# A change to a kernel

A Trainium2 kernel in Tile for eight cores. Each change is traced through the code before it is run; then its result is given, and at the end why.

## The inputs

From the reference program:

~~~python
kernel_name = 'mk_seq_postln_d1_jaxref_r4_1a6f00'
~~~

The reference program's inputs, by name, type and shape, before any split over the cores:

~~~text
L0_attn_hidden_states: bfloat16 [8, 512, 256]
L0_attn_Wq: bfloat16 [256, 256]
L0_attn_Wk: bfloat16 [256, 256]
L0_attn_fc1_w: bfloat16 [16, 1]
L0_attn_fc1_b: bfloat16 [16]
L0_attn_fc2_w: bfloat16 [256, 16]
L0_attn_fc2_b: bfloat16 [256]
L0_ffn_P_w: bfloat16 [64, 256]
L0_ffn_U1: bfloat16 [12, 64]
L0_ffn_U2: bfloat16 [12, 64]
L0_ffn_U3: bfloat16 [12, 64]
L0_ffn_W1: bfloat16 [12, 256, 256]
L0_ffn_W2: bfloat16 [12, 256, 256]
L0_ffn_b2: bfloat16 [12, 256]
~~~

## The kernel

This version passes the check below.

~~~python
import math
import ml_dtypes
import numpy as np
import concourse.bass as bass
import concourse.tile as tile
from concourse import mybir
from concourse.libnrt import (
    PhysicalAddress,
    get_dma_mask_from_physical,
    logical_to_physical_core_id,
)
BF = mybir.dt.bfloat16
F32 = mybir.dt.float32
U32 = mybir.dt.uint32
ALU = mybir.AluOpType
ACT = mybir.ActivationFunctionType
ET = mybir.EngineType
CORES = ("core_a", "core_b", "hbm")
NE = 12
KS = 3
ND = 32
def input_shard_spec():
    return {"L0_attn_hidden_states": (CORES, None, None)}
def _consts():
    bf = ml_dtypes.bfloat16
    p = np.arange(128)
    ident = np.eye(128, dtype=np.float32)
    cm = np.eye(256, dtype=np.float32) - 1.0 / 256.0
    cm = cm.reshape(2, 128, 256).transpose(1, 0, 2).reshape(128, 512)
    mask = np.where(p[None, :] > p[:, None], -1e30, 0.0).astype(np.float32)
    iota = np.tile(np.arange(NE, dtype=np.float32) / 64.0, (128, 2))
    mats = np.concatenate([ident, mask, cm, iota], axis=1).astype(bf)
    inv_freq = (np.float32(32.0) ** (-np.arange(0, 256, 2, dtype=np.float32) / np.float32(256))).astype(np.float32)
    ang = (np.arange(512, dtype=np.float32)[None, :] * inv_freq[:, None]).astype(np.float32)
    rope = np.concatenate([np.cos(ang), np.sin(ang)], axis=1).astype(bf)
    return mats, rope
def kernel(tc, ins, outs):
    nc = tc.nc
    out = outs[0]
    g = {k.replace("L0_attn_", "").replace("L0_ffn_", ""): v[(slice(None),) * len(v.shape)]
         for k, v in ins.items()}
    x = g["hidden_states"].flatten_outer_dims()
    mats_np, rope_np = _consts()
    mats_d = nc.inline_tensor(mats_np, name="mats")
    rope_d = nc.inline_tensor(rope_np, name="ropetab")
    with (
        tc.sbuf_pool(name="cst", bufs=1) as cst,
        tc.psum_pool(name="pmm", bufs=3) as pmm,
        tc.psum_pool(name="pacc", bufs=1) as pacc,
        tc.psum_pool(name="pwarm", bufs=1) as pwarm,
        tc.manual_schedule(),
    ):
        def sb(shape, dt, name):
            return cst.tile(shape, dt, name=name)
        def bank(name):
            return pmm.tile([128, 512], F32, name=name, tag="mm")
        def abank(k, name, shape=(128, 512), dt=F32):
            return pacc.tile(list(shape), dt, name=name, tag="a%d" % k)
        mm = nc.tensor.matmul
        xt = sb([128, 2, 512], BF, "xt")
        wqkt = sb([128, 2, 2, 256], BF, "wqkt")
        wt = [sb([128, 2, NE * 256], BF, "wt%d" % li) for li in range(2)]
        mats = sb([128, 792], BF, "mats_sb")
        rope = sb([128, 2, 512], BF, "rope_sb")
        wb = sb([128, 2, 17], BF, "wb")
        fc2n = sb([128, 2, 49], BF, "fc2n")
        u_sb = sb([36, 64], BF, "u_sb")
        pw = sb([64, 256], BF, "pw")
        b2 = sb([36, 256], BF, "b2sb")
        warm = sb([128, 512], BF, "warm")
        nc.vector.memset(warm[:], 0.0)
        nc.vector.memset(wb[:, 0], 0.0)
        nc.vector.memset(wb[:, 1], 1.0)
        nc.vector.memset(fc2n[:], 0.0)
        nc.vector.memset(b2[:], 0.0)
        nc.sync.dma_start_transpose(out=xt[:], in_=x[:, :])
        nc.sync.dma_start_transpose(out=wqkt[:, 0], in_=g["Wq"][:, :])
        nc.sync.dma_start_transpose(out=wqkt[:, 1], in_=g["Wk"][:, :])
        for li in range(2):
            w_flat = g["W%d" % (li + 1)].flatten_outer_dims()
            for r0 in range(0, NE * 256, 1536):
                nc.sync.dma_start_transpose(out=wt[li][:, :, r0:r0 + 1536], in_=w_flat[r0:r0 + 1536, :])
        with nc.allow_non_contiguous_dma(reason="tiny columns"):
            nc.scalar.dma_start(out=mats[:], in_=mats_d[:, :])
            for k in range(3):
                nc.scalar.dma_start(out=u_sb[k * 12:(k + 1) * 12, :], in_=g["U%d" % (k + 1)][:, :])
            nc.scalar.preload_act_table_set("natural_log_exp_and_others")
            nc.scalar.dma_start(out=rope[:], in_=rope_d[:, :].rearrange("p (a t) -> p a t", a=2))
            nc.gpsimd.dma_start(out=pw[:], in_=g["P_w"][:, :])
            nc.gpsimd.dma_start(out=fc2n[:, :, 0:16], in_=g["fc2_w"].rearrange("(c p) j -> p c j", p=128))
            nc.gpsimd.dma_start(
                out=fc2n[:, :, 16:17], in_=g["fc2_b"][:].rearrange("(c p o) -> p c o", p=128, o=1))
            nc.gpsimd.dma_start(out=wb[:, 0, 0:16], in_=g["fc1_w"].rearrange("j o -> o j").to_broadcast([128, 16]))
            nc.gpsimd.dma_start(out=wb[:, 1, 0:16], in_=g["fc1_b"][:].unsqueeze(0).to_broadcast([128, 16]))
            nc.gpsimd.dma_start(out=b2[24:36, :], in_=g["b2"][:, :])
        ident = mats[:, 0:128]
        maskn = mats[:, 128:256]
        cm = mats[:, 256:768].rearrange("p (c d) -> p c d", c=2)
        iota = mats[0:1, 768:792]
        ones1 = sb([128, 1], BF, "ones1")
        nc.vector.memset(ones1[:], 1.0)
        onesr = sb([128, 1], BF, "onesr")
        nc.vector.memset(onesr[:], 1.0)
        nc.vector.memset(onesr[0:ND, :], 0.0)
        ones256 = sb([128, 1], BF, "ones256")
        nc.vector.memset(ones256[:], 1.0 / 256.0)
        mhalf = sb([128, 4], F32, "mhalf")
        nc.vector.memset(mhalf[:], -0.5)
        lnc = sb([128, 3], F32, "lnc")
        nc.vector.memset(lnc[:, 0:1], 1e-5 * 2.0 ** -64)
        nc.vector.memset(lnc[:, 1:2], -32.0 * math.log(2.0))
        nc.vector.memset(lnc[:, 2:3], 32.0 * math.log(2.0))
        recv = [sb([128, 7, 256], BF, "recv%d" % i) for i in range(4)]
        wps = pwarm.tile([128, 512], F32, name="wps", tag="w")
        def busy(k, dst=None):
            dst = dst or wps
            for _ in range(k):
                mm(dst[:], lhsT=warm[:, 0:128], rhs=warm[:], start=True, stop=True)
        busy(9)
        pmean = sb([64, 1], F32, "pmean")
        pchi = sb([64, 256], BF, "pchi")
        pclo = sb([64, 256], BF, "pclo")
        nc.vector.reduce_sum(pmean[:], pw[:], axis=mybir.AxisListType.X)
        nc.vector.tensor_scalar_mul(pmean[:], pmean[:], 1.0 / 256.0)
        nc.vector.tensor_scalar(out=pchi[:], in0=pw[:], scalar1=pmean[:], scalar2=None, op0=ALU.subtract)
        nc.vector.scalar_tensor_tensor(out=pclo[:], in0=pw[:], scalar=pmean[:], in1=pchi[:],
                                       op0=ALU.subtract, op1=ALU.subtract)
        ut_ps = abank(0, "ut_ps", (128, 1024), BF)
        nc.tensor.transpose(ut_ps[0:64, 0:36], u_sb[:], mats[0:36, 0:36])
        ut = sb([64, 36], BF, "ut")
        nc.vector.tensor_copy(ut[:], ut_ps[0:64, 0:36])
        gps = abank(0, "g_ps")
        for c in range(2):
            for k, p_ in enumerate((pchi, pclo)):
                mm(gps[:, c * 36:(c + 1) * 36], lhsT=p_[:, c * 128:(c + 1) * 128], rhs=ut[:],
                   start=(c == 0 and k == 0), stop=(c == 1 and k == 1))
        ghi = sb([128, 2, 36], BF, "ghi")
        glo = sb([128, 2, 36], BF, "glo")
        gv = gps[:, 0:72].rearrange("p (c k) -> p c k", c=2)
        nc.vector.tensor_copy(ghi[:], gv)
        nc.vector.tensor_sub(glo[:], gv, ghi[:])
        nc.vector.tensor_copy(fc2n[:, :, 32:49], fc2n[:, :, 0:17])
        iotaf = sb([1, 24], F32, "iotaf")
        nc.vector.tensor_scalar_add(iotaf[:], iota, 512.0 - ND)
        GRP = ((0, 1), (1, 3))
        TS = [slice(i0 * 128, (i0 + T) * 128) for i0, T in GRP]
        NT = [T * 128 for _, T in GRP]
        rqk = sb([128, 2, 2, 512], BF, "rqk")
        o_sb = sb([128, 4], F32, "o_sb")
        qk = [sb([128, 2, 2, n], BF, "qk%d" % h) for h, n in enumerate(NT)]
        m1 = [sb([128, 4, n], BF, "m1%d" % h) for h, n in enumerate(NT)]
        m2 = [sb([128, 4, n], BF, "m2%d" % h) for h, n in enumerate(NT)]
        def qk_mm(h):
            n, ts = NT[h], TS[h]
            ps = None
            for oc in range(2):
                for a in range(2):
                    if h == 1:
                        ps = abank(3, "qk_ps") if oc + a == 0 else bank("qk_ps")
                    elif ps is None:
                        ps = abank(1, "qkA_ps")
                    k = 0 if h == 1 else oc * 2 + a
                    o = ps[:, k * n:(k + 1) * n]
                    for dc in range(2):
                        mm(o, lhsT=wqkt[:, a, dc, oc * 128:(oc + 1) * 128], rhs=xt[:, dc, ts],
                           start=(dc == 0), stop=(dc == 1))
                    if h == 1:
                        nc.scalar.copy(qk[h][:, oc, a], o)
            if h == 0:
                nc.scalar.copy(qk[h][:], ps[:].rearrange("p (b a t) -> p b a t", a=2, b=2))
        def rope_mul(h, b, k, eng):
            n, ts = NT[h], TS[h]
            s = slice(2 * b, 2 * b + 2)
            for m in ((m1, m2)[k],):
                eng.tensor_mul(m[h][:, s], qk[h][:, b], rope[:, k, ts].unsqueeze(1).to_broadcast([128, 2, n]))
        def rope_add(h):
            nc.vector.tensor_sub(rqk[:, 0, :, TS[h]], m1[h][:, 0:2], m2[h][:, 2:4])
            nc.vector.tensor_add(rqk[:, 1, :, TS[h]], m1[h][:, 2:4], m2[h][:, 0:2])
        def scores(i):
            ps = abank(3, "s_ps") if i == 3 else bank("s_ps")
            n = (i + 1) * 128
            for dh in range(2):
                mm(ps[:, 0:n], lhsT=rqk[:, dh, 0, i * 128:n], rhs=rqk[:, dh, 1, 0:n],
                   start=(dh == 0), stop=False)
            mm(ps[:, i * 128:n], lhsT=ident, rhs=maskn, start=False, stop=True)
            return ps
        def expsum(i, ps):
            n = (i + 1) * 128
            junk = cst.tile([128, 512], BF, name="junk", tag="junk", bufs=2)
            nc.scalar.activation(out=junk[:, 0:n], in_=ps[:, 0:n], func=ACT.Exp, scale=1.0 / 16.0,
                                 accum_out=o_sb[:, i:i + 1])
        qk_mm(0)
        qk_mm(1)
        V, P = nc.vector, nc.gpsimd
        for b in range(2):
            for k in range(2):
                rope_mul(0, b, k, V)
        rope_add(0)
        fps = abank(2, "f_ps")
        for c in range(2):
            mm(fps[0:49, 0:256], lhsT=fc2n[:, c, :], rhs=cm[:, c, :], start=(c == 0), stop=(c == 1))
        hps = abank(0, "h_ps")
        for c in range(2):
            for k, g_ in enumerate((ghi, glo)):
                mm(hps[0:49, 0:36], lhsT=fc2n[:, c, :], rhs=g_[:, c, :],
                   start=(c == 0 and k == 0), stop=(c == 1 and k == 1))
        s0 = scores(0)
        expsum(0, s0)
        busy(1)
        fhi = sb([49, 256], BF, "fhi")
        flo = sb([49, 256], BF, "flo")
        hhi = sb([49, 36], BF, "hhi")
        hlo = sb([49, 36], BF, "hlo")
        nc.scalar.copy(fhi[:], fps[0:49, 0:256])
        nc.vector.tensor_copy(hhi[:], hps[0:49, 0:36])
        nc.vector.tensor_sub(hlo[:], hps[0:49, 0:36], hhi[:])
        rope_mul(1, 0, 1, P)
        rope_mul(1, 0, 0, V)
        class R:
            pass
        rs_ = []
        uh = sb([128, 2, 512], BF, "uch")
        for h in range(2):
            r = R()
            T, n = GRP[h][1], NT[h]
            r.T, r.n, r.i0 = T, n, GRP[h][0]
            r.r32 = sb([128, T, 17], F32, "r32_%d" % h)
            r.rhl = sb([128, T, 49], BF, "rhl%d" % h)
            nc.gpsimd.memset(r.rhl[:], 0.0)
            r.rt = sb([49, n], BF, "rt%d" % h)
            r.sq = sb([128, 2, n], BF, "sq%d" % h)
            r.uh = uh[:, :, TS[h]]
            r.ve = sb([128, T], F32, "ve%d" % h)
            r.eps = sb([128, T], F32, "eps%d" % h)
            r.ln = sb([128, T], F32, "ln%d" % h)
            r.sc = sb([128, T, 3], F32, "sc%d" % h)
            r.rstd = r.sc[:, :, 0]
            G = 3 * T
            r.m8 = sb([128, G, 8], F32, "m8_%d" % h)
            r.dm = sb([128, G, 12], F32, "dm%d" % h)
            r.mk = sb([128, G, 12], BF, "mk%d" % h)
            r.ssum = sb([128, G], F32, "ssum%d" % h)
            r.cw = sb([128, T, 36], BF, "c_%d" % h)
            rs_.append(r)
        def z_x(h):
            r = rs_[h]
            r.zp = abank(1 + h, "z_ps%d" % h)
            for t in range(r.T):
                tk = slice((r.i0 + t) * 128, (r.i0 + t + 1) * 128)
                for c in range(2):
                    for k, g_ in enumerate((ghi, glo)):
                        mm(r.zp[:, t * 36:(t + 1) * 36], lhsT=xt[:, c, tk], rhs=g_[:, c, :],
                           start=(t == 0 and c == 0 and k == 0), stop=False)
        def uc_x(h):
            r = rs_[h]
            if h == 0:
                b = r.ucb = abank(0, "uc_ps0")
                r.uc = [b[:, 0:128], b[:, 128:256]]
            else:
                r.uc = [abank(k, "uc_ps%d" % (k + 1))[:, 0:r.n] for k in range(2)]
            for c in range(2):
                for dc in range(2):
                    mm(r.uc[c], lhsT=cm[:, dc, c * 128:(c + 1) * 128], rhs=xt[:, dc, TS[h]],
                       start=(dc == 0 and (h == 1 or c == 0)), stop=False)
        def hid(h, t):
            r = rs_[h]
            i = r.i0 + t
            nc.vector.scalar_tensor_tensor(out=r.r32[:, t], in0=wb[:, 0], scalar=o_sb[:, i:i + 1],
                                           in1=wb[:, 1], op0=ALU.mult, op1=ALU.add)
        def hid_hi(h):
            r = rs_[h]
            nc.vector.tensor_scalar_max(r.rhl[:, :, 0:17], r.r32[:], 0.0)
        def hid_lo(h):
            r = rs_[h]
            nc.vector.scalar_tensor_tensor(out=r.rhl[:, :, 32:49], in0=r.r32[:], scalar=0.0,
                                           in1=r.rhl[:, :, 0:17], op0=ALU.max, op1=ALU.subtract)
            r.tps = pmm.tile([128, 1024], BF, name="rt_ps", tag="mm")
            for t in range(r.T):
                nc.tensor.transpose(r.tps[0:49, t * 128:(t + 1) * 128], r.rhl[:, t], ident)
        def hid_copy(h):
            r = rs_[h]
            nc.scalar.copy(r.rt[:], r.tps[0:49, 0:r.n])
        def z_r(h):
            r = rs_[h]
            for k, h_ in enumerate((hhi, hlo)):
                for t in range(r.T):
                    mm(r.zp[:, t * 36:(t + 1) * 36], lhsT=r.rt[:, t * 128:(t + 1) * 128], rhs=h_[:],
                       start=False, stop=(k == 1 and t == r.T - 1))
        def uc_r(h):
            r = rs_[h]
            for c in range(2):
                cs = slice(c * 128, (c + 1) * 128)
                mm(r.uc[c], lhsT=fhi[:, cs], rhs=r.rt[:], start=False, stop=False)
                mm(r.uc[c], lhsT=flo[:, cs], rhs=r.rt[:], start=False, stop=(h == 1 or c == 1))
        def uc_copy(h):
            r = rs_[h]
            nc.scalar.copy(r.uh, r.ucb[:, 0:256].rearrange("p (c t) -> p c t", c=2))
            nc.scalar.activation(out=r.sq[:], in_=r.uh, func=ACT.Square)
        def uc_copy_act(h):
            r = rs_[h]
            for c in range(2):
                nc.scalar.copy(uh[:, c, TS[h]], r.uc[c])
        def square_dve(h):
            r = rs_[h]
            for c in range(2):
                nc.vector.tensor_mul(r.sq[:, c], uh[:, c, TS[h]], uh[:, c, TS[h]])
        def var(h):
            r = rs_[h]
            r.var = wps if h else abank(3, "var_ps")
            for t in range(r.T):
                for c in range(2):
                    mm(r.var[:, t:t + 1], lhsT=r.sq[:, c, t * 128:(t + 1) * 128], rhs=ones256[:],
                       start=(t == 0 and c == 0), stop=(t == r.T - 1 and c == 1))
        def rstd(h):
            r = rs_[h]
            if h == 1:
                nc.scalar.activation(out=r.ln[:], in_=r.var[:, 0:r.T], func=ACT.Ln, bias=lnc[:, 0:1],
                                     scale=2.0 ** -64)
                nc.scalar.activation(out=r.rstd, in_=r.ln[:], func=ACT.Exp, scale=-0.5, bias=lnc[:, 1:2])
                nc.scalar.activation(out=r.sc[:, :, 1:3], in_=r.ln[:].unsqueeze(2).to_broadcast([128, r.T, 2]),
                                     func=ACT.Exp, scale=0.5, bias=lnc[:, 2:3])
                return
            nc.vector.tensor_scalar_add(r.ve[:], r.var[:, 0:r.T], 1e-5)
            nc.gpsimd.tensor_tensor(out=r.rstd, in0=r.ve[:], in1=mhalf[:, 0:r.T], op=ALU.pow)
        def top3(h):
            r = rs_[h]
            G = 3 * r.T
            zv = r.zp[:, 0:36 * r.T].rearrange("p (s e) -> p s e", s=G)
            for s in range(G):
                nc.vector.max(out=r.m8[:, s, :], in_=r.zp[:, s * 12:(s + 1) * 12])
            nc.vector.tensor_tensor(out=r.mk[:], in0=zv, in1=r.m8[:, :, 2:3].to_broadcast([128, G, 12]),
                                    op=ALU.is_lt)
            nc.vector.tensor_sub(r.dm[:], zv, r.m8[:, :, 0:1].to_broadcast([128, G, 12]))
        def mask(h):
            r = rs_[h]
            nc.vector.scalar_tensor_tensor(out=r.dm[:], in0=r.mk[:], scalar=-1e30, in1=r.dm[:],
                                           op0=ALU.mult, op1=ALU.add)
        def scale_exp(h):
            r = rs_[h]
            if h == 0:
                nc.scalar.activation(out=r.dm[:], in_=r.dm[:], func=ACT.Exp, scale=r.sc[:, 0, 0:1])
                return
            dmt = r.dm[:].rearrange("p (t s) e -> p t (s e)", t=r.T)
            nc.vector.tensor_mul(dmt, dmt, r.rstd.unsqueeze(2).to_broadcast([128, r.T, 36]))
            nc.scalar.activation(out=r.dm[:], in_=r.dm[:], func=ACT.Exp)
        def std(h):
            r = rs_[h]
            nc.vector.tensor_mul(r.sc[:, :, 1:3], r.ve[:].unsqueeze(2).to_broadcast([128, r.T, 2]),
                                 r.sc[:, :, 0:1].to_broadcast([128, r.T, 2]))
            nc.vector.tensor_scalar_mul(r.eps[:], r.ve[:], 1e-5)
        def weights_steps(h):
            r = rs_[h]
            T = r.T
            sv = r.ssum[:].rearrange("p (t s) -> p t s", t=T)
            return [
                lambda: nc.vector.reduce_sum(r.ssum[:], r.dm[:], axis=mybir.AxisListType.X),
                lambda: nc.vector.reciprocal(r.ssum[:], r.ssum[:]),
                lambda: nc.vector.tensor_mul(sv, sv, r.sc[:]),
                lambda: nc.vector.tensor_mul(
                    r.cw[:].rearrange("p t (s e) -> p t s e", s=3),
                    r.dm[:].rearrange("p (t s) e -> p t s e", t=T),
                    sv.unsqueeze(3).to_broadcast([128, T, 3, 12])),
            ]
        key = sb([1, 24], F32, "key")
        k8 = sb([1, 2, 8], F32, "k8")
        pk = sb([1, 24], U32, "pk")
        def count():
            cps = bank("cnt_ps")
            for t in range(4):
                r, k = (rs_[1], 3 * (t - 1)) if t else (rs_[0], 0)
                mm(cps[0:1, 0:24], lhsT=(ones1 if t else onesr)[:],
                   rhs=r.mk[:, k:k + 2, :].rearrange("p s e -> p (s e)"), start=(t == 0), stop=(t == 3))
            return cps
        def rank_steps(cps):
            def idx_(k):
                return lambda: nc.vector.max_index(out=pk[:, k * KS:k * KS + 8], in_max=k8[:, k, :],
                                                   in_values=key[:, k * 12:(k + 1) * 12])
            def top_(k):
                return lambda: nc.vector.max(out=k8[:, k, :], in_=key[:, k * 12:(k + 1) * 12])
            return [
                lambda: nc.vector.tensor_sub(key[:], iotaf[:], cps[0:1, 0:24]),
                top_(0), top_(1), idx_(0), idx_(1),
                lambda: nc.vector.tensor_tensor(out=pk[:, 2 * KS:2 * KS + 1], in0=k8[:, 0, KS:KS + 1],
                                                in1=k8[:, 1, KS:KS + 1], op=ALU.max),
            ]
        why = "indices of the 12-wide maxima are below 12, and a count is at most 512 tokens"
        def load(n0, n1, engines, top):
            return nc.values_load_multi_w_load_instructions(
                pk[0:1, n0:n1], engines=engines, min_val=0, max_val=top,
                skip_runtime_bounds_check_because=why)[1]
        def cw_bcast(t, col):
            c = rs_[1].cw[:, t - 1, col] if t else rs_[0].cw[:, 0, col]
            return c.to_broadcast([128, 128])
        diag = [sb([ND, NE, ND], BF, "diag%d" % k) for k in range(2)]
        yTs = sb([128, 2, 512], BF, "yTs")
        onesD = sb([ND, 128], BF, "onesD")
        nc.gpsimd.memset(onesD[:], 1.0)
        nc.gpsimd.memset(yTs[:], 0.0)
        def diagD():
            sh = [ND, NE, ND]
            for k, eng in enumerate((nc.vector, nc.gpsimd)):
                eng.tensor_mul(diag[k][:], rs_[0].cw[0:ND, 0, k * NE:(k + 1) * NE].unsqueeze(2).to_broadcast(sh),
                               mats[0:ND, 0:ND].unsqueeze(1).to_broadcast(sh))
        def cbD(k, dst, copy):
            ps = bank("cbD_ps")
            mm(ps[:, 0:NE * ND], lhsT=onesD[:], rhs=diag[k][:].rearrange("p e t -> p (e t)"),
               start=True, stop=True)
            copy(dst[:], ps[:, 0:NE * ND].rearrange("p (e t) -> p e t", e=NE))
        def one(c):
            return slice(c, c + 1)
        cT = sb([36, 512], BF, "cT")
        def scaled(dst, src, cb, eng=None):
            sh = list(dst.shape)
            (eng or nc.vector).tensor_mul(dst, src.unsqueeze(1).to_broadcast(sh), cb.unsqueeze(2).to_broadcast(sh))
        def ffn1(acc, t, xe, ks, experts, first, last):
            for k, e in zip(ks, experts):
                for hc in range(2):
                    for dc in range(2):
                        w0 = e * 256 + hc * 128
                        lhs = wt[0][:, dc, w0:w0 + 128] if isinstance(e, int) else wt[0][:, dc, bass.ds(w0, 128)]
                        mm(acc[:, hc, t], lhsT=lhs, rhs=xe(k, dc),
                           start=(k == first and dc == 0 and hc == 0), stop=(k == last and dc == 1 and hc == 1))
        def residual(t, first=True):
            for c in range(2):
                mm(y[t][:, c * 128:(c + 1) * 128], lhsT=uh[:, c, t * 128:(t + 1) * 128], rhs=ident,
                   start=(first and c == 0), stop=False)
        def bias(t):
            mm(y[t], lhsT=cT[:, t * 128:(t + 1) * 128], rhs=b2[:], start=False, stop=False)
        def ffn2(t, ii):
            for k, e in enumerate(ii):
                for hc in range(2):
                    mm(y[t], lhsT=he[:, k, hc, t * 128:(t + 1) * 128], rhs=wt[1][:, hc, bass.ds(e * 256, 256)],
                       start=False, stop=(k == KS - 1 and hc == 1))
        lns = {}
        yns = []
        for i in range(4):
            lns[i] = (sb([128, 6], F32, "st%d" % i), sb([128, 2], F32, "mv%d" % i), sb([128, 2], F32, "rs%d" % i))
            yns.append(sb([128, 256], BF, "yn%d" % i))
        def eps_(i):
            return rs_[1].eps[:, i - 1:i] if i else rs_[0].eps[:]
        def ln2_stats(i, y):
            st, mv, rs = lns[i]
            nc.vector.bn_stats(out=st[:], in_=y)
            nc.vector.bn_aggr(out=mv[:], in_=st[:])
        def ln2_pow(i):
            _, mv, rs = lns[i]
            nc.gpsimd.tensor_add(rs[:, 1:2], mv[:, 1:2], eps_(i))
            nc.gpsimd.tensor_tensor(out=rs[:, 0:1], in0=rs[:, 1:2], in1=mhalf[:, 0:1], op=ALU.pow)
        def ln2_sqrt(i):
            _, mv, rs = lns[i]
            nc.scalar.activation(out=rs[:, 0:1], in_=mv[:, 1:2], func=ACT.Sqrt, bias=eps_(i))
        def ln2_apply(i, y, eng):
            _, mv, rs = lns[i]
            yn = yns[i]
            if i > 0:
                nc.vector.reciprocal(rs[:, 0:1], rs[:, 0:1])
            if eng is nc.scalar:
                nc.vector.tensor_scalar(out=rs[:, 1:2], in0=mv[:, 0:1], scalar1=rs[:, 0:1], scalar2=-1.0,
                                        op0=ALU.mult, op1=ALU.mult)
                nc.scalar.activation(out=yn[:], in_=y, func=ACT.Identity, scale=rs[:, 0:1], bias=rs[:, 1:2])
            else:
                nc.vector.tensor_scalar(out=yn[:], in0=y, scalar1=mv[:, 0:1], scalar2=rs[:, 0:1],
                                        op0=ALU.subtract, op1=ALU.mult)
        def exchange(yns):
            for arm in tc.SwitchCoreId([ET.Pool, ET.SP]):
                rank_ = arm.logical % 8
                base = arm.logical - rank_
                for i, yn in enumerate(yns):
                    rows = slice(i * 128, (i + 1) * 128)
                    if rank_ == 0:
                        nc.gpsimd.dma_start(out=out[0, rows, :], in_=yn[:])
                        cc.wait_entry_barrier(synchronizes=[recv[i][:]])
                        total = 0
                        for r in range(1, 8):
                            sp = logical_to_physical_core_id(base + r, arm.node_id_4)
                            total += get_dma_mask_from_physical(sp, arm.pa.phys).bit_count()
                        cc.wait_inc(cc.sems[i], total, acquire=[recv[i][:]])
                        nc.sync.dma_start(out=out[1:8, rows, :].rearrange("r p d -> p r d"), in_=recv[i][:])
                    else:
                        tp = logical_to_physical_core_id(base, arm.node_id_4)
                        pa = PhysicalAddress.from_phys(tp, node_id=arm.node_id_4)
                        cc.remote_dma(
                            recv[i][:, rank_ - 1, :], yn[:], remote_sem=cc.sems[i],
                            pid=pa.pnc, routing_id=pa.rid,
                            dma_engine_mask=get_dma_mask_from_physical(arm.pa.phys, tp))
        cbD1 = sb([128, NE, ND], BF, "cbD1")
        cbD2 = sb([128, NE, ND], BF, "cbD2")
        xeD = sb([128, NE, 2, ND], BF, "xeD")
        heD = sb([128, NE, 2, ND], BF, "heD")
        hTD = sb([128, 2, ND], BF, "hTD")
        cb1 = sb([128, KS + NE, 512], BF, "cb1")
        cb2 = sb([128, KS + NE, 512], BF, "cb2")
        xe = sb([128, KS + NE, 2, 512], BF, "xe")
        he = sb([128, KS + NE, 2, 512], BF, "he")
        hT = sb([128, 2, 512], BF, "hT")
        nc.gpsimd.memset(he[:, :, :, 0:ND], 0.0)
        z_x(0)
        uc_x(0)
        busy(3)
        hid(0, 0)
        rope_mul(1, 1, 0, V)
        hid_hi(0)
        hid_lo(0)
        hid_copy(0)
        rope_mul(1, 1, 1, V)
        nc.vector.tensor_sub(flo[:], fps[0:49, 0:256], fhi[:])
        z_x(1)
        z_r(0)
        uc_r(0)
        uc_copy(0)
        busy(2)
        rope_add(1)
        top3(0)
        mask(0)
        sps = [scores(1)]
        var(0)
        rstd(0)
        sps += [scores(2), scores(3)]
        expsum(1, sps[0])
        expsum(2, sps[1])
        scale_exp(0)
        expsum(3, sps[2])
        hid(1, 0)
        hid(1, 1)
        std(0)
        ws = weights_steps(0)
        for f in ws[:-1]:
            f()
        hid(1, 2)
        ws[-1]()
        uc_x(1)
        busy(1)
        hid_hi(1)
        hid_lo(1)
        diagD()
        hid_copy(1)
        cbD(0, cbD1, V.tensor_copy)
        cbD(1, cbD2, nc.scalar.copy)
        scaled(xeD[:], uh[:, :, 0:ND], cbD1[:], nc.gpsimd)
        accD = abank(2, "accD")[:, 0:2 * ND].rearrange("p (c t) -> p c t", c=2)
        def ffn1D(es):
            ffn1(accD, slice(0, ND), lambda k, dc: xeD[:, k, dc], es, es, 0, NE - 1)
        z_r(1)
        uc_r(1)
        r = rs_[1]
        for c in range(2):
            nc.scalar.activation(out=r.sq[:, c], in_=r.uc[c], func=ACT.Square)
        nc.scalar.copy(uh[:, 0, TS[1]], r.uc[0])
        busy(1)
        top3(1)
        var(1)
        cps = count()
        rstd(1)
        nc.scalar.copy(uh[:, 1, TS[1]], r.uc[1])
        ffn1D(range(NE))
        rk = rank_steps(cps)
        mask(1)
        for f in rk[:3]:
            f()
        scale_exp(1)
        for f in rk[3:]:
            f()
        nc.vector.tensor_scalar(out=r.eps[:], in0=r.var[:, 0:r.T], scalar1=1e-5, scalar2=1e-5,
                                op0=ALU.add, op1=ALU.mult)
        y = [pwarm.tile([128, 512], F32, name="y0", tag="w")[:, 0:256], abank(3, "y1")[:, 0:256]]
        accs = [abank(1, "acc0"), None]
        nc.scalar.preload_act_table_set("gelu_and_others")
        busy(1, accs[0])
        residual(0)
        residual(1)
        coll = tc.collective(replica_groups=[list(range(8))], shared_outs=[r_[:] for r_ in recv], sems=4)
        with coll as cc:
            idx = load(0, 2 * KS, [ET.PE], NE - 1)
            idx, idx2 = idx[:KS], idx[KS:]
            for f in weights_steps(1):
                f()
            more = load(2 * KS, 2 * KS + 1, [ET.PE, ET.Activation, ET.DVE], 1)[0]
            SEG = [slice(ND, 256), slice(256, 512)]
            def tk(t):
                return slice(t * 128, (t + 1) * 128)
            def tx(t):
                return slice(ND, 128) if t == 0 else tk(t)
            def av(h):
                n = SEG[h].stop - SEG[h].start
                return accs[h][:, 0:2 * n].rearrange("p (c t) -> p c t", c=2)
            def gelu(h):
                nc.scalar.activation(out=hT[:, :, SEG[h]], in_=av(h), func=ACT.Gelu)
            def f1(h, ks, es):
                t = SEG[h]
                ffn1(av(h), slice(0, t.stop - t.start), lambda k, dc: xe[:, k, dc, t], ks, es, ks[0], ks[-1])
            def cb_mm(ii, t, name):
                ps = bank(name)
                for k, i in enumerate(ii):
                    mm(ps[:, tk(k)], lhsT=cw_bcast(t, bass.ds(i, 1)), rhs=ident, start=True, stop=True)
                return ps
            def cb_copy(dst, t, ps):
                nc.scalar.copy(dst[:, 0:KS, tk(t)], ps[:, 0:KS * 128].rearrange("p (k t) -> p k t", k=KS))
            def xes(t, k0, k1):
                scaled(xe[:, k0:k1, :, t], uh[:, :, t], cb1[:, k0:k1, t])
            def hes(t, k0, k1):
                scaled(he[:, k0:k1, :, t], hT[:, :, t], cb2[:, k0:k1, t])
            def y_first(t):
                for c in range(2):
                    mm(y[t][0:ND, tk(c)], lhsT=yTs[:, c, 0:ND], rhs=ident, start=False, stop=False)
            def y_all(t, last):
                for c in range(2):
                    mm(y[t][:, tk(c)], lhsT=yTs[:, c, tk(t)], rhs=ident, start=False, stop=(last and c == 1))
            y0c = sb([128, 256], F32, "y0c")
            def first_stats():
                nc.vector.tensor_copy(y0c[:], y[0])
                nc.vector.bn_stats(out=lns[0][0][:], in_=y0c[:])
            idx2w = [i + 12 for i in idx2]
            ps = [cb_mm(idx, t, "cb1_ps") for t in range(3)]
            cb_copy(cb1, 0, ps[0])
            nc.scalar.activation(out=hTD[:], in_=accD, func=ACT.Gelu)
            xes(tx(0), 0, KS)
            cb_copy(cb1, 1, ps[1])
            xes(tx(1), 0, KS)
            scaled(heD[:], hTD[:], cbD2[:])
            cb_copy(cb1, 2, ps[2])
            xes(tx(2), 0, KS)
            cb_copy(cb2, 0, cb_mm(idx2w, 0, "cb2_ps"))
            ps = cb_mm(idx, 3, "cb1_ps")
            ctp = pmm.tile([128, 1024], BF, name="cT_ps", tag="mm")
            for t in range(4):
                nc.tensor.transpose(ctp[0:36, tk(t)], (rs_[1].cw[:, t - 1] if t else rs_[0].cw[:, 0]), ident)
            cb_copy(cb1, 3, ps)
            xes(tx(3), 0, KS)
            nc.scalar.copy(cT[:], ctp[0:36, 0:512])
            f1(0, range(KS), idx)
            gelu(0)
            hes(tx(0), 0, KS)
            cb_copy(cb2, 1, cb_mm(idx2w, 1, "cb2_ps"))
            yTp = abank(0, "yTp")
            for e in range(NE):
                for oc in range(2):
                    for hc in range(2):
                        w0 = e * 256 + oc * 128
                        mm(yTp[:, oc * ND:(oc + 1) * ND], lhsT=wt[1][:, hc, w0:w0 + 128], rhs=heD[:, e, hc],
                           start=(e == 0 and oc == 0 and hc == 0), stop=(e == NE - 1 and oc == 1 and hc == 1))
            nc.vector.tensor_copy(yTs[:, :, 0:ND], yTp[:, 0:2 * ND].rearrange("p (c t) -> p c t", c=2))
            accs[1] = abank(2, "acc1")
            y.append(abank(1, "y2")[:, 0:256])
            bias(0)
            bias(1)
            y_first(0)
            ffn2(0, idx2)
            first_stats()
            ps = [cb_mm(idx2w, t, "cb2_ps") for t in range(2, 4)]
            cb_copy(cb2, 2, ps[0])
            y.append(abank(0, "y3")[:, 0:256])
            with tc.If(more < 1) as cmp:
                f1(1, range(KS), idx)
                cb_copy(cb2, 3, ps[1])
                nc.vector.bn_aggr(out=lns[0][1][:], in_=lns[0][0][:])
            with cmp.Else():
                for e in range(NE):
                    for b_, dst in ((0, cb1), (12, cb2)):
                        ps = bank("cb_ps")
                        mm(ps[:], lhsT=mats[0:36, one(b_ + e)].to_broadcast([36, 128]), rhs=cT[:], start=True, stop=True)
                        nc.scalar.copy(dst[:, KS + e, :], ps[:])
                    xes(slice(0, 512), KS + e, KS + e + 1)
                hps_ = [bank("hs_ps") for _ in range(2)]
                for e in range(NE):
                    for hc in range(2):
                        for dc in range(2):
                            w0 = e * 256 + hc * 128
                            mm(hps_[hc][:], lhsT=wt[0][:, dc, w0:w0 + 128], rhs=xe[:, KS + e, dc, :],
                               start=(e == 0 and dc == 0), stop=(e == NE - 1 and dc == 1))
                for hc in range(2):
                    nc.scalar.activation(out=hT[:, hc, :], in_=hps_[hc][:], func=ACT.Gelu)
                for e in range(NE):
                    hes(slice(ND, 512), KS + e, KS + e + 1)
                nc.vector.memset(cb2[:, 0:KS, :], 0.0)
                ysp = [bank("ys_ps") for _ in range(2)]
                for e in range(NE):
                    for oc in range(2):
                        for hc in range(2):
                            w0 = e * 256 + oc * 128
                            mm(ysp[oc][:], lhsT=wt[1][:, hc, w0:w0 + 128], rhs=he[:, KS + e, hc, :],
                               start=(e == 0 and hc == 0), stop=(e == NE - 1 and hc == 1))
                for oc in range(2):
                    nc.scalar.copy(yTs[:, oc, ND:512], ysp[oc][:, ND:512])
                residual(0)
                bias(0)
                for t in range(2):
                    y_all(t, t == 0)
                first_stats()
                nc.vector.bn_aggr(out=lns[0][1][:], in_=lns[0][0][:])
            ln2_pow(0)
            hes(tx(1), 0, KS)
            ln2_apply(0, y0c[:], nc.vector)
            ffn2(1, idx2)
            gelu(1)
            nc.scalar.preload_act_table_set("sqrt_and_others")
            ln2_stats(1, y[1])
            ln2_sqrt(1)
            for t in range(2, 4):
                residual(t)
                bias(t)
                y_all(t, False)
            hes(tx(2), 0, KS)
            ffn2(2, idx2)
            hes(tx(3), 0, KS)
            ffn2(3, idx2)
            ln2_apply(1, y[1], nc.scalar)
            ln2_stats(2, y[2])
            ln2_sqrt(2)
            ln2_apply(2, y[2], nc.scalar)
            ln2_stats(3, y[3])
            ln2_sqrt(3)
            ln2_apply(3, y[3], nc.vector)
            exchange(yns)
~~~

## The check

Each version is built for the chip and then run in the instruction-level simulator with its race detector on. The run must end, and the outputs must be finite and agree with the reference within bounds. A version can fail by a data race, a semaphore race, a deadlock, NaN or inf, wrong values, a read of memory that it has not written, or a refusal by the build. The simulator fills memory that was never written with NaN and refuses most reads of bytes that still belong to an earlier tile. Tile gives a tile its slot at its first write; tiles of one tag take their slots in the order in which the code first writes them, while other ready work may be reordered; a deadlock over slots is found when the kernel is built.

## Change 1, to the kernel above

~~~diff
--- before.py
+++ after.py
@@ -442,18 +442,13 @@
             st, mv, rs = lns[i]
             nc.vector.bn_stats(out=st[:], in_=y)
             nc.vector.bn_aggr(out=mv[:], in_=st[:])
-        def ln2_pow(i):
-            _, mv, rs = lns[i]
-            nc.gpsimd.tensor_add(rs[:, 1:2], mv[:, 1:2], eps_(i))
-            nc.gpsimd.tensor_tensor(out=rs[:, 0:1], in0=rs[:, 1:2], in1=mhalf[:, 0:1], op=ALU.pow)
         def ln2_sqrt(i):
             _, mv, rs = lns[i]
             nc.scalar.activation(out=rs[:, 0:1], in_=mv[:, 1:2], func=ACT.Sqrt, bias=eps_(i))
         def ln2_apply(i, y, eng):
             _, mv, rs = lns[i]
             yn = yns[i]
-            if i > 0:
-                nc.vector.reciprocal(rs[:, 0:1], rs[:, 0:1])
+            nc.vector.reciprocal(rs[:, 0:1], rs[:, 0:1])
             if eng is nc.scalar:
                 nc.vector.tensor_scalar(out=rs[:, 1:2], in0=mv[:, 0:1], scalar1=rs[:, 0:1], scalar2=-1.0,
                                         op0=ALU.mult, op1=ALU.mult)
@@ -565,16 +560,10 @@
         y = [pwarm.tile([128, 512], F32, name="y0", tag="w")[:, 0:256], abank(3, "y1")[:, 0:256]]
         accs = [abank(1, "acc0"), None]
         nc.scalar.preload_act_table_set("gelu_and_others")
-        busy(1, accs[0])
-        residual(0)
-        residual(1)
         coll = tc.collective(replica_groups=[list(range(8))], shared_outs=[r_[:] for r_ in recv], sems=4)
         with coll as cc:
             idx = load(0, 2 * KS, [ET.PE], NE - 1)
             idx, idx2 = idx[:KS], idx[KS:]
-            for f in weights_steps(1):
-                f()
-            more = load(2 * KS, 2 * KS + 1, [ET.PE, ET.Activation, ET.DVE], 1)[0]
             SEG = [slice(ND, 256), slice(256, 512)]
             def tk(t):
                 return slice(t * 128, (t + 1) * 128)
@@ -605,19 +594,22 @@
             def y_all(t, last):
                 for c in range(2):
                     mm(y[t][:, tk(c)], lhsT=yTs[:, c, tk(t)], rhs=ident, start=False, stop=(last and c == 1))
-            y0c = sb([128, 256], F32, "y0c")
-            def first_stats():
-                nc.vector.tensor_copy(y0c[:], y[0])
-                nc.vector.bn_stats(out=lns[0][0][:], in_=y0c[:])
             idx2w = [i + 12 for i in idx2]
-            ps = [cb_mm(idx, t, "cb1_ps") for t in range(3)]
+            ps = [cb_mm(idx, 0, "cb1_ps")]
+            busy(1, accs[0])
+            residual(0)
+            residual(1)
+            for f in weights_steps(1):
+                f()
+            more = load(2 * KS, 2 * KS + 1, [ET.PE, ET.Activation, ET.DVE], 1)[0]
+            ps += [cb_mm(idx, t, "cb1_ps") for t in range(1, 3)]
             cb_copy(cb1, 0, ps[0])
-            nc.scalar.activation(out=hTD[:], in_=accD, func=ACT.Gelu)
             xes(tx(0), 0, KS)
             cb_copy(cb1, 1, ps[1])
             xes(tx(1), 0, KS)
+            nc.scalar.activation(out=hTD[:], in_=accD, func=ACT.Gelu)
+            cb_copy(cb1, 2, ps[2])
             scaled(heD[:], hTD[:], cbD2[:])
-            cb_copy(cb1, 2, ps[2])
             xes(tx(2), 0, KS)
             cb_copy(cb2, 0, cb_mm(idx2w, 0, "cb2_ps"))
             ps = cb_mm(idx, 3, "cb1_ps")
@@ -625,42 +617,23 @@
             for t in range(4):
                 nc.tensor.transpose(ctp[0:36, tk(t)], (rs_[1].cw[:, t - 1] if t else rs_[0].cw[:, 0]), ident)
             cb_copy(cb1, 3, ps)
-            xes(tx(3), 0, KS)
             nc.scalar.copy(cT[:], ctp[0:36, 0:512])
             f1(0, range(KS), idx)
             gelu(0)
-            hes(tx(0), 0, KS)
-            cb_copy(cb2, 1, cb_mm(idx2w, 1, "cb2_ps"))
-            yTp = abank(0, "yTp")
-            for e in range(NE):
-                for oc in range(2):
-                    for hc in range(2):
-                        w0 = e * 256 + oc * 128
-                        mm(yTp[:, oc * ND:(oc + 1) * ND], lhsT=wt[1][:, hc, w0:w0 + 128], rhs=heD[:, e, hc],
-                           start=(e == 0 and oc == 0 and hc == 0), stop=(e == NE - 1 and oc == 1 and hc == 1))
-            nc.vector.tensor_copy(yTs[:, :, 0:ND], yTp[:, 0:2 * ND].rearrange("p (c t) -> p c t", c=2))
+            ps = cb_mm(idx2w, 1, "cb2_ps")
             accs[1] = abank(2, "acc1")
-            y.append(abank(1, "y2")[:, 0:256])
-            bias(0)
-            bias(1)
-            y_first(0)
-            ffn2(0, idx2)
-            first_stats()
-            ps = [cb_mm(idx2w, t, "cb2_ps") for t in range(2, 4)]
-            cb_copy(cb2, 2, ps[0])
-            y.append(abank(0, "y3")[:, 0:256])
             with tc.If(more < 1) as cmp:
+                xes(tx(3), 0, KS)
                 f1(1, range(KS), idx)
-                cb_copy(cb2, 3, ps[1])
-                nc.vector.bn_aggr(out=lns[0][1][:], in_=lns[0][0][:])
+                cb_copy(cb2, 1, ps)
             with cmp.Else():
                 for e in range(NE):
                     for b_, dst in ((0, cb1), (12, cb2)):
-                        ps = bank("cb_ps")
-                        mm(ps[:], lhsT=mats[0:36, one(b_ + e)].to_broadcast([36, 128]), rhs=cT[:], start=True, stop=True)
-                        nc.scalar.copy(dst[:, KS + e, :], ps[:])
+                        pe_ = bank("cb_ps")
+                        mm(pe_[:], lhsT=mats[0:36, one(b_ + e)].to_broadcast([36, 128]), rhs=cT[:], start=True, stop=True)
+                        nc.scalar.copy(dst[:, KS + e, :], pe_[:])
                     xes(slice(0, 512), KS + e, KS + e + 1)
-                hps_ = [bank("hs_ps") for _ in range(2)]
+                hps_ = [bank("hs_ps"), accs[1]]
                 for e in range(NE):
                     for hc in range(2):
                         for dc in range(2):
@@ -671,7 +644,9 @@
                     nc.scalar.activation(out=hT[:, hc, :], in_=hps_[hc][:], func=ACT.Gelu)
                 for e in range(NE):
                     hes(slice(ND, 512), KS + e, KS + e + 1)
-                nc.vector.memset(cb2[:, 0:KS, :], 0.0)
+                nc.vector.memset(cb2[:, 0:KS, 0:256], 0.0)
+                for r in rs_:
+                    nc.vector.memset(r.cw[:, :, 12:24], 0.0)
                 ysp = [bank("ys_ps") for _ in range(2)]
                 for e in range(NE):
                     for oc in range(2):
@@ -681,33 +656,40 @@
                                start=(e == 0 and hc == 0), stop=(e == NE - 1 and hc == 1))
                 for oc in range(2):
                     nc.scalar.copy(yTs[:, oc, ND:512], ysp[oc][:, ND:512])
-                residual(0)
-                bias(0)
                 for t in range(2):
-                    y_all(t, t == 0)
-                first_stats()
-                nc.vector.bn_aggr(out=lns[0][1][:], in_=lns[0][0][:])
-            ln2_pow(0)
+                    y_all(t, False)
+            gelu(1)
+            yTp = abank(0, "yTp")
+            for e in range(NE):
+                for oc in range(2):
+                    for hc in range(2):
+                        w0 = e * 256 + oc * 128
+                        mm(yTp[:, oc * ND:(oc + 1) * ND], lhsT=wt[1][:, hc, w0:w0 + 128], rhs=heD[:, e, hc],
+                           start=(e == 0 and oc == 0 and hc == 0), stop=(e == NE - 1 and oc == 1 and hc == 1))
+            nc.vector.tensor_copy(yTs[:, :, 0:ND], yTp[:, 0:2 * ND].rearrange("p (c t) -> p c t", c=2))
+            hes(tx(0), 0, KS)
             hes(tx(1), 0, KS)
-            ln2_apply(0, y0c[:], nc.vector)
-            ffn2(1, idx2)
-            gelu(1)
+            ps = [cb_mm(idx2w, t, "cb2_ps") for t in range(2, 4)]
+            for t in range(2):
+                bias(t)
+            y += [abank(k, "y%d" % (3 - k))[:, 0:256] for k in (1, 0)]
+            residual(2)
+            bias(2)
+            y_all(2, False)
+            y_first(0)
+            for t in range(2, 4):
+                cb_copy(cb2, t, ps[t - 2])
             nc.scalar.preload_act_table_set("sqrt_and_others")
-            ln2_stats(1, y[1])
-            ln2_sqrt(1)
-            for t in range(2, 4):
-                residual(t)
-                bias(t)
-                y_all(t, False)
-            hes(tx(2), 0, KS)
-            ffn2(2, idx2)
-            hes(tx(3), 0, KS)
-            ffn2(3, idx2)
-            ln2_apply(1, y[1], nc.scalar)
-            ln2_stats(2, y[2])
-            ln2_sqrt(2)
-            ln2_apply(2, y[2], nc.scalar)
-            ln2_stats(3, y[3])
-            ln2_sqrt(3)
-            ln2_apply(3, y[3], nc.vector)
+            for t in range(4):
+                if t == 3:
+                    residual(t)
+                    bias(t)
+                    y_all(t, False)
+                if t > 1:
+                    hes(tx(t), 0, KS)
+                ffn2(t, idx2)
+            for t in range(4):
+                ln2_stats(t, y[t])
+                ln2_sqrt(t)
+                ln2_apply(t, y[t], nc.scalar if t < 3 else nc.vector)
             exchange(yns)
~~~

### Trace

1. The diff in order.
   - `ln2_pow` is removed, and `ln2_apply` takes the reciprocal of `rs[:, 0:1]` for every tile.
   - `busy(1, accs[0])`, `residual(0)`, `residual(1)`, `weights_steps(1)` and the `more` load move behind the first `cb_mm` (tags a1, w, a3, mm; `cw`, `pk`).
   - `y0c` and `first_stats` go.
   - The `hTD` Gelu and `heD` shift by a few lines.
   - `xes(tx(3))` and `cb_copy(cb2, 1, ps)` move into the If; `yTp`, `bias` and `y_first` move behind it.
   - In the Else, `hps_[1]` becomes `accs[1]` (tag a2), the `cb2` memset covers columns 0:256, and `r.cw[:, :, 12:24]` is zeroed. `y_all(0)` and `y_all(1)` run without a new `residual`/`bias`.
   - Behind the If: `gelu(1)`, `yTp` (a0), `hes`, two `cb_mm`, `y2` (a1), `y3` (a0), the `ffn2` loop, then four layer norms.

2. Does the first `cb_mm` read weights not yet written? `cb_mm(idx, 0)` reads `rs_[0].cw[:, 0, col]`, written by `ws[-1]()` of group 0 well before. Tiles 1 and 2 read `rs_[1].cw`, and those `cb_mm` calls stand after `for f in weights_steps(1): f()`. Tile tracks the dependence from VectorE to TensorE. `idx` is loaded on PE before, and `idx2w` needs only `idx2`.

3. Slots of tag mm (three). `cnt_ps` and the two `cbD_ps` have readers already issued: `rk[0]` and the two `cbD` copies. cb1 tiles 0, 1 and 2 then take three slots.
   - cb2 tile 0 needs the release by `cb_copy(cb1, 0, ps[0])`, cb1 tile 3 that of copy 1, and `ctp` that of copy 2.
   - ACT order is copy 0, copy 1, `hTD` Gelu, copy 2. The Gelu waits only for `ffn1D`, which PE issued earlier.
   - VectorE runs xes 0, xes 1, `heD` (waits for `hTD` and `cbD2`), xes 2. None waits for a later PE instruction.
   - cb2 tile 1 takes the slot freed by the cb2 tile 0 copy.
   There is no cycle here.

4. Tags w, a1, a3. `y0` takes the slot of `wps` at `residual(0)`; the last reader of `wps` is the `r.eps` `tensor_scalar` (through `r.var`), issued above. `acc0` follows `uc_ps2`, whose Square and copy are issued. `y1` follows the i=3 score tile, read by `expsum(3)`. No later line touches `wps`: every `busy` after it has `accs[0]` as destination.

5. Tag a2. `accD` is read by the `hTD` Gelu before the If. `acc1` is first written inside it: in the If by `f1(1)`, with n = 256 and so columns 0:512; in the Else by `hps_[1]`, also 512 columns. Is `gelu(1)` behind the If a read of unwritten PSUM on the Else path? `hps_ = [bank("hs_ps"), accs[1]]` writes all 128 × 512, so it reads finite sums on either path.

6. Values on the If path. `f1(0)` reads `xe` columns 32:256, filled by `xes(tx(0))` and `xes(tx(1))`. `f1(1)` reads 256:512: tile 2 is filled before the If and tile 3 by the first line inside it, after `cb_copy(cb1, 3, ps)`. `cb_copy(cb2, 1, ps)` sits in the If, and `hes(tx(1))` follows. cb2 tile 0 was copied above. Tiles 2 and 3 are copied after the If, before their `hes`.

7. Values on the Else path. The pending question is whether the top-3 route still adds something.
   - `cb2[:, 0:KS, 0:256]` is zero, so `hes` for tiles 0 and 1 gives zero in `he[:, 0:KS]`.
   - For tiles 2 and 3, cb2 is built after the Else from `cw` columns `i + 12`, thus 12..23, which the Else zeroed; the products are zero and `hT` is finite.
   - Is `cT` harmed by the zeroed `cw`? The four transposes into `ctp` stand before the If, so the bias and the Else's own `cT` broadcasts hold the true weights. The memset's write after PE's reads is a tracked dependence.
   - `for r in rs_` rebinds `r`; the helpers bind their own, and the last outer use, `r.eps`, is earlier.

8. Is the pending cb2 tile 1 lost in the Else? Its only reader is in the If branch, which the build sees first. The Else now names its banks `pe_`, so `ps` is not replaced. Its mm tiles are 24 `cb_ps`, one `hs_ps` and two `ys_ps`; each is read soon after it is written.

9. Accumulation of y. `residual(0)` has `start` at c == 0, which by the Trainium skill's PSUM page clears the bank's bits; c == 1 then overwrites its columns, and the rest accumulate. In the Else, `y_all(0, False)` reads `yTs` columns 0:32, still the GpSimd zeros since the `yTp` copy now comes afterwards; `y_first(0)` adds those 32 tokens once. On the If path `yTs` columns 32:512 are zero, so `y_all(2)` and `y_all(3)` add nothing. Each of the four tiles gets residual, bias and its expert terms exactly once; `ffn2` ends with stop.

10. `y2` and `y3`. `abank(1, "y2")` is first written in `residual(2)`; `acc0` was last read by `gelu(0)`. `abank(0, "y3")` is made after `yTp` and first written at `residual(3)`, after the `yTs` copy reads `yTp`. The a0 order of first writes is `yTp`, `y3`, the code order. The list `y` holds y0, y1, y2, y3 in index order.

11. After the If, can PE and ACT wait on each other? PE needs two mm slots for cb2 tiles 2 and 3: three slots exist and nothing is live. `y_first(0)` waits for the VectorE `yTs` copy, which waits only for `yTp`. `ffn2(2)` waits for `hes(tx(2))`, which needs `cb_copy(cb2, 2, …)` and `gelu(1)`, both earlier on ACT. `hes(tx(3))` needs the next copy. All edges point backwards.

12. Layer norm. Tile 0 now uses sqrt(var + eps) and a reciprocal, instead of pow −0.5: the same quantity. `eps_(0)` is `rs_[0].eps[:]`, [128, 1], written by `std(0)`; as a bias pointer it has the shape that tiles 1 to 3 use. The Sqrt set is preloaded after the last Gelu and copies. ACT Identity and VectorE `bn_stats` read y from PSUM, which the skill's PSUM page allows; two engines on one bank are serialised by Tile. `ln2_pow` and `first_stats` have no caller left.

13. Engines within the branch are PE, ACT and VectorE, matching the `more` load's list. `he[:, :, :, 0:ND]` zeros still cover `ffn2(0)` and `ysp`. `hT` columns 0:32 are unread on the If path, as `tx(0)` starts at 32. The exchange lines are untouched.

14. Weighing: no fault was found. The riskiest access is `gelu(1)` behind both branches, closed by `hps_ = [bank("hs_ps"), accs[1]]`; next is cb2 for tiles 2 and 3 on the Else path, closed by the memset of `r.cw[:, :, 12:24]`. The forecast is a pass, with some residue for slot handling across the branches.

Verdict before the run: it passes the check (chance of passing: 87 in 100).

### Result

The version passed the check.

## Why change 1 passed

A near version read memory that it had not written, or went out of bounds:

~~~text
concourse.bass_interp.WorkerFailure: Worker process crashed during simulation: 1 (exit code 1), 2 (exit code 1), 3 (exit code 1), 4 (exit code 1), 5 (exit code 1), 6 (exit code 1), 7 (exit code 1), 8 (exit code 1)
Worker 1 raised RuntimeError: Attempt to read data for sbuf tensor xe_320 (id: 103) accessed memory that's partially uninitialized
(The other workers' errors are in this exception's `raised`, and on stderr.)
~~~

From that version to this one:

~~~diff
--- before.py
+++ after.py
@@ -624,7 +624,7 @@
             accs[1] = abank(2, "acc1")
             with tc.If(more < 1) as cmp:
+                xes(tx(3), 0, KS)
                 f1(1, range(KS), idx)
                 cb_copy(cb2, 1, ps)
-                xes(tx(3), 0, KS)
             with cmp.Else():
                 for e in range(NE):
~~~

The easiest break is the first FFN of the second segment. `f1(1, range(KS), idx)` takes `t = SEG[1]`, columns 256:512, and reads `xe[:, k, dc, t]` for three slots. Tile 2, columns 256:384, is filled by `xes(tx(2), 0, KS)` ahead of the If. Tile 3, columns 384:512, is filled only by `xes(tx(3), 0, KS)`, which the change moved into the If arm. `he` columns 0:ND are preset by a memset, but no memset covers `xe`; on this path nothing else writes slots 0 to 2 there. In the passing version the line stands first in the arm, so it precedes the matmuls in code order and the read depends on the write.

The near version differs only in that this line stands last in the arm. The matmuls then precede the sole write of those columns, and in straight code like this arm the dependences that Tile derives from code order do not make a read wait for a write coded after it. Its message fits: sbuf tensor `xe_320` read while "partially uninitialized", that is, tile 2 written and tile 3 not. The message names the tensor, not the instruction; in the printed code `f1(1)` is the only reader of columns 384:512 of slots 0 to 2. The rule comes from the check's text: never-written memory may as a rule not be read.

On a chip. No chip run of this version is shown, and a pass in the simulator leaves that open.

The trace in hindsight. The forecast was right. Step 6 decided it: it split columns 256:512 into tile 2 before the If and tile 3 by "the first line inside it", which is the line the near version misplaces. Step 14 ranked `gelu(1)` and the late cb2 tiles as the riskiest accesses and left this one out, though step 6 had closed it.

Step 8's count "24 `cb_ps`, one `hs_ps` and two `ys_ps`" is right; its words "each is read soon after it is written" are only loose, since `hs_ps` and both `ys_ps` are held through a whole 12-expert loop and read right after it. The slots still suffice. Its remark on which branch the build sees first follows from the code order of the two arms.

The pass settles the residue about a deadlock over slots, which is found when the kernel is built. The near version's message places worker 1 in the If arm, since only `f1(1)` reads the unwritten columns, so the values of the Else path may be not run.

To carry over. When a producer is moved into an If arm beside its consumer, list the column ranges the consumer reads and check that each is written on an earlier line of that arm or before the If.
